# Cross-attention softmax: shift, exponential and row sums redistributed between VectorE and ScalarE

A Trainium2 kernel in raw Bass, reviewed for correctness before it was run.

## The reference

~~~python
import numpy as np
import jax
import jax.numpy as jnp
def _softmax(x, axis=-1):
    return jax.nn.softmax(x, axis=axis)
def _gelu(x):
    return jax.nn.gelu(x, approximate=True)
def _silu(x):
    return jax.nn.silu(x)
def _sigmoid(x):
    return jax.nn.sigmoid(x)
def _layernorm(x, axis=-1, eps=1e-05):
    m = jnp.mean(x, axis=axis, keepdims=True)
    v = jnp.var(x, axis=axis, keepdims=True)
    return (x - m) / jnp.sqrt(v + eps)
def _scatter_add(tgt, idx, src, axis=0):
    return tgt.at[idx].add(src)
def _segment_sum(src, seg, n):
    return jax.ops.segment_sum(src, seg, n)
kernel_name = 'mk_perceiver_d1_seqx_r2_2d3ca2'
def setup_inputs(seed: int=0):
    np.random.seed(seed)
    _w = jnp.asarray
    def _rec_inputs():
        import jax
        import jax.numpy as jnp
        _rk = jax.random.key(seed)
        x = -0.0002928 + 1 * jax.random.normal(jax.random.fold_in(_rk, 1), (64, 64, 512), jnp.float32)
        _lenS = 64 - jax.random.randint(jax.random.fold_in(_rk, 7), (64,), 0, max(1, 64 // 4) + 1, jnp.int32)
        _lenS2 = 512 - jax.random.randint(jax.random.fold_in(_rk, 8), (64,), 0, max(1, 512 // 4) + 1, jnp.int32)
        _ctx_1024P = jax.random.normal(jax.random.fold_in(_rk, 11), (64, 16, 512), jnp.float32)
        _ctx_1024c = jax.random.dirichlet(jax.random.fold_in(_rk, 511), 0.3 * jnp.ones((16,), jnp.float32), (64, 512))
        _ctx_1024t = jnp.einsum('bsk,bkd->bsd', _ctx_1024c, _ctx_1024P)
        _ctx_1024t = _ctx_1024t * jax.lax.rsqrt(jnp.mean(jnp.square(_ctx_1024t)) + 1e-12) * 0.953939
        ctx_1024 = -1.39393e-06 + 0.999914 * (_ctx_1024t + 0.3 * jax.random.normal(jax.random.fold_in(_rk, 611), (64, 512, 512), jnp.float32))
        _validS = jnp.arange(64)[None, :] < _lenS[:, None]
        _validS2 = jnp.arange(512)[None, :] < _lenS2[:, None]
        _causal = jnp.tril(jnp.ones((64, 64), dtype=bool))
        mask_1x1xSxS2_bk1 = jnp.broadcast_to(_validS2[0:1, None, None, :], (1, 1, 64, 512))
        return (x, ctx_1024, mask_1x1xSxS2_bk1)
    x, ctx_1024, mask_1x1xSxS2_bk1 = _rec_inputs()
    def _L0_xattn_setup():
        import jax, jax.numpy as jnp
        import numpy as np
        HEADS = 16
        D_MODEL = 512
        D_K = D_MODEL // HEADS
        B, S = (2, 1024)
        key = jax.random.key(seed)
        k = jax.random.split(key, 7)
        Q = jax.random.normal(k[0], (B, S, D_MODEL), dtype=jnp.float32)
        K = jax.random.normal(k[1], (B, S, D_MODEL), dtype=jnp.float32)
        V = jax.random.normal(k[2], (B, S, D_MODEL), dtype=jnp.float32)
        mask = jnp.triu(jnp.ones((S, S), dtype=bool), k=1)[None, None, :, :]
        scale = 1.0 / np.sqrt(D_MODEL)
        W_Q = jax.random.normal(k[3], (D_MODEL, D_MODEL), dtype=jnp.float32) * scale
        W_K = jax.random.normal(k[4], (D_MODEL, D_MODEL), dtype=jnp.float32) * scale
        W_V = jax.random.normal(k[5], (D_MODEL, D_MODEL), dtype=jnp.float32) * scale
        W_O = jax.random.normal(k[6], (D_MODEL, D_MODEL), dtype=jnp.float32) * scale
        return {'Q': Q, 'K': K, 'V': V, 'mask': mask, 'W_Q': W_Q, 'W_K': W_K, 'W_V': W_V, 'W_O': W_O}
    _L0_xattn_all = _L0_xattn_setup()
    _L0_xattn_in = {k: v for k, v in _L0_xattn_all.items() if k in ('W_Q', 'W_K', 'W_V', 'W_O')}
    del _L0_xattn_all
    def _L0_attn_setup():
        import jax, jax.numpy as jnp
        import numpy as np
        EMBED_DIM = 512
        NUM_HEADS = 16
        TOP_K = 64
        key = jax.random.key(seed)
        ks = jax.random.split(key, 9)
        B, S, E = (2, 1024, EMBED_DIM)
        sc = 1.0 / np.sqrt(E)
        inp = {'x': jax.random.normal(ks[0], (B, S, E), dtype=jnp.float32)}
        names = ['Wq', 'bq', 'Wk', 'bk', 'Wv', 'bv', 'Wo', 'bo']
        for i, n in enumerate(names):
            if n.startswith('W'):
                inp[n] = jax.random.normal(ks[i + 1], (E, E), dtype=jnp.float32) * sc
            else:
                inp[n] = jnp.zeros((E,), dtype=jnp.float32)
        return inp
    _L0_attn_all = _L0_attn_setup()
    _L0_attn_in = {k: v for k, v in _L0_attn_all.items() if k in ('Wq', 'bq', 'Wk', 'bk', 'Wv', 'bv', 'Wo', 'bo')}
    del _L0_attn_all
    def _L0_ffn_setup():
        import jax, jax.numpy as jnp
        import numpy as np
        EPS = 1e-05
        def _quantize(W):
            gamma = jnp.mean(jnp.abs(W))
            return jnp.clip(jnp.round(W / (gamma + EPS)), -1.0, 1.0)
        key = jax.random.key(seed)
        k_x, k_w1, k_b1, k_w2, k_b2 = jax.random.split(key, 5)
        n_embd = 512
        d_ff = 4 * n_embd
        B, S = (4, 2048)
        bound1 = 1.0 / np.sqrt(n_embd)
        bound2 = 1.0 / np.sqrt(d_ff)
        x = jax.random.normal(k_x, (B, S, n_embd), dtype=jnp.float32)
        W1 = jax.random.uniform(k_w1, (d_ff, n_embd), jnp.float32, -bound1, bound1)
        b1 = jax.random.uniform(k_b1, (d_ff,), jnp.float32, -bound1, bound1)
        W2 = jax.random.uniform(k_w2, (n_embd, d_ff), jnp.float32, -bound2, bound2)
        b2 = jax.random.uniform(k_b2, (n_embd,), jnp.float32, -bound2, bound2)
        return {'x': x, 'W1': W1, 'b1': b1, 'W2': W2, 'b2': b2}
    _L0_ffn_all = _L0_ffn_setup()
    _L0_ffn_in = {k: v for k, v in _L0_ffn_all.items() if k in ('W1', 'b1', 'W2', 'b2')}
    del _L0_ffn_all
    return {'x': x, 'ctx_1024': ctx_1024, 'mask_1x1xSxS2_bk1': mask_1x1xSxS2_bk1, 'L0_xattn_W_Q': _L0_xattn_in['W_Q'], 'L0_xattn_W_K': _L0_xattn_in['W_K'], 'L0_xattn_W_V': _L0_xattn_in['W_V'], 'L0_xattn_W_O': _L0_xattn_in['W_O'], 'L0_attn_Wq': _L0_attn_in['Wq'], 'L0_attn_bq': _L0_attn_in['bq'], 'L0_attn_Wk': _L0_attn_in['Wk'], 'L0_attn_bk': _L0_attn_in['bk'], 'L0_attn_Wv': _L0_attn_in['Wv'], 'L0_attn_bv': _L0_attn_in['bv'], 'L0_attn_Wo': _L0_attn_in['Wo'], 'L0_attn_bo': _L0_attn_in['bo'], 'L0_ffn_W1': _L0_ffn_in['W1'], 'L0_ffn_b1': _L0_ffn_in['b1'], 'L0_ffn_W2': _L0_ffn_in['W2'], 'L0_ffn_b2': _L0_ffn_in['b2']}
def reference(x, ctx_1024, mask_1x1xSxS2_bk1, L0_xattn_W_Q, L0_xattn_W_K, L0_xattn_W_V, L0_xattn_W_O, L0_attn_Wq, L0_attn_bq, L0_attn_Wk, L0_attn_bk, L0_attn_Wv, L0_attn_bv, L0_attn_Wo, L0_attn_bo, L0_ffn_W1, L0_ffn_b1, L0_ffn_W2, L0_ffn_b2):
    import jax
    import jax.numpy as jnp
    def _L0_xattn_ref(Q, K, V, mask, W_Q, W_K, W_V, W_O):
        import jax, jax.numpy as jnp
        import numpy as np
        HEADS = 16
        D_MODEL = 512
        D_K = D_MODEL // HEADS
        B, S = (2, 1024)
        q = Q @ W_Q.T
        k = K @ W_K.T
        v = V @ W_V.T
        def split(x):
            b, s, _ = x.shape
            return x.reshape(b, s, HEADS, D_K).transpose(0, 2, 1, 3)
        q, k, v = (split(q), split(k), split(v))
        e = jnp.einsum('bhqd,bhkd->bhqk', q, k) / jnp.sqrt(jnp.float32(D_K))
        e = jnp.where(mask, -jnp.inf, e)
        w = jax.nn.softmax(e, axis=-1)
        a = jnp.einsum('bhqk,bhkd->bhqd', w, v)
        b = a.shape[0]
        heads = a.transpose(0, 2, 1, 3).reshape(b, -1, D_MODEL)
        return heads @ W_O.T
    def _L0_attn_ref(x, Wq, bq, Wk, bk, Wv, bv, Wo, bo):
        import jax, jax.numpy as jnp
        import numpy as np
        EMBED_DIM = 512
        NUM_HEADS = 16
        TOP_K = 64
        B, S, E = x.shape
        H = NUM_HEADS
        D = E // H
        k = min(TOP_K, S)
        def proj(W, b):
            return (x @ W.T + b).reshape(B, S, H, D).transpose(0, 2, 1, 3)
        Q, K, V = (proj(Wq, bq), proj(Wk, bk), proj(Wv, bv))
        scores = jnp.einsum('bhqd,bhkd->bhqk', Q, K) / jnp.sqrt(jnp.float32(D))
        _, topi = jax.lax.top_k(scores, k)
        bb = jnp.arange(B)[:, None, None, None]
        hh = jnp.arange(H)[None, :, None, None]
        qq = jnp.arange(S)[None, None, :, None]
        sparse_mask = jnp.zeros_like(scores).at[bb, hh, qq, topi].set(1.0)
        attn = jax.nn.softmax(scores * sparse_mask, axis=-1)
        out = jnp.einsum('bhqk,bhkd->bhqd', attn, V)
        out = out.transpose(0, 2, 1, 3).reshape(B, S, E)
        return out @ Wo.T + bo
    def _L0_ffn_ref(x, W1, b1, W2, b2):
        import jax, jax.numpy as jnp
        import numpy as np
        EPS = 1e-05
        def _quantize(W):
            gamma = jnp.mean(jnp.abs(W))
            return jnp.clip(jnp.round(W / (gamma + EPS)), -1.0, 1.0)
        Wq1 = _quantize(W1)
        Wq2 = _quantize(W2)
        h = jax.nn.relu(jnp.einsum('bsd,fd->bsf', x, Wq1) + b1)
        out = jnp.einsum('bsf,df->bsd', h, Wq2) + b2
        return out
    x = x + _L0_xattn_ref(_layernorm(x, axis=-1), ctx_1024, ctx_1024, mask_1x1xSxS2_bk1, L0_xattn_W_Q, L0_xattn_W_K, L0_xattn_W_V, L0_xattn_W_O)
    x = x + _L0_attn_ref(_layernorm(x, axis=-1), L0_attn_Wq, L0_attn_bq, L0_attn_Wk, L0_attn_bk, L0_attn_Wv, L0_attn_bv, L0_attn_Wo, L0_attn_bo)
    x = x + _L0_ffn_ref(_layernorm(x, axis=-1), L0_ffn_W1, L0_ffn_b1, L0_ffn_W2, L0_ffn_b2)
    return x
_drawn_inputs = setup_inputs
def setup_inputs(seed=0):
    import zlib
    import numpy as np
    out = dict(_drawn_inputs(seed))
    spreads = {'L0_attn_bq': (0.0, 0.753),
     'L0_attn_bk': (0.0, 2.0),
     'L0_attn_bv': (0.0, 0.1),
     'L0_attn_bo': (0.0, 0.1)}
    factors = {'L0_ffn_b1': 44.529, 'L0_ffn_b2': 64.0}
    for name, (base, spread) in spreads.items():
        noise = np.random.default_rng([zlib.crc32(name.encode()), seed]).standard_normal(out[name].shape)
        drawn = base * np.exp(spread * noise) if base else spread * noise
        out[name] = jnp.asarray(drawn.astype(out[name].dtype))
    for name, factor in factors.items():
        out[name] = (out[name] * factor).astype(out[name].dtype)
    return out
~~~

## The kernel before

This version passed the check below.

Parts that the change does not touch are left out, as marked.

~~~python
from collections import namedtuple
from contextlib import ExitStack
import concourse.bass as bass
import concourse.mybir as mybir
F32 = mybir.dt.float32
F32R = mybir.dt.float32r
I32 = mybir.dt.int32
U8 = mybir.dt.uint8
ALU = mybir.AluOpType
ACT = mybir.ActivationFunctionType
AXIS = mybir.AxisListType
P = 128
BATCHES, SEQ, D, KEYS = 64, 64, 512, 512
HEADS = 16
DK = D // HEADS
DC = D // P
PAIRS = HEADS // 2
TOKENS = BATCHES * SEQ
FF = 4 * D
FC = FF // P
KEY_TILES = KEYS // P
SCORE_SCALE = float(DK) ** -0.5
MASKED = -1e30
LN_EPS = 1e-5
QUANT_EPS = 1e-5
# ... lines 26 to 69 left out
def build(nc, x, ctx, mask, w_cross, w_self, bq, bk, bv, bo, w1, b1, w2, b2,
          out):
    x1 = nc.dram_tensor("x1", (TOKENS, D), F32, kind="Internal").ap()
    x2 = nc.dram_tensor("x2", (TOKENS, D), F32, kind="Internal").ap()
    outer = ExitStack()
    with outer:
        def sem(name):
            return outer.enter_context(nc.semaphore(name))
        def sems(name):
            return [sem(f"{name}_{i}") for i in range(2)]
        def sb(stack, name, shape, dt=F32):
            return stack.enter_context(nc.sbuf_tensor(name, shape, dt))
        PJ = [outer.enter_context(nc.psum_tensor(f"project_{i}", [P, 512], F32)) for i in range(2)]
        S = outer.enter_context(nc.psum_tensor("scores", [P, 1024], F32))
        PT = outer.enter_context(nc.psum_tensor("probs_t_psum", [P, 1024], F32))
        PV = outer.enter_context(nc.psum_tensor("attended_t", [P, 2, 512], F32))
        YB = [S[:, 0:512], S[:, 512:1024], PT[:, 0:512], PT[:, 512:1024]]
        XB = [PV[:, 0, :], PV[:, 1, :]]
        ident = sb(outer, "ident", [P, P])
        ones = sb(outer, "ones", [P, P])
        minus_half = sb(outer, "minus_half", [P, 1])
        ln_eps = sb(outer, "ln_eps", [P, 1])
        flag_i = sb(outer, "only_last_tile", [1, 2], I32)
        stats = sb(outer, "ln_stats_buf", [P, 4, 6])
        stats_seen = sb(outer, "stats_seen", [1, 1])
        mean_var = sb(outer, "mean_var", [P, 4, 2])
        var_eps = sb(outer, "var_eps", [P, 4, 1])
        rstd = sb(outer, "rstd", [P, 4, 1])
        abs_sum = sb(outer, "abs_sum", [P, 2, FC])
        abs_total = sb(outer, "abs_total", [P, 2])
        thresh = sb(outer, "thresholds", [P, 2, 2])
        row_max = sb(outer, "row_max", [P, HEADS])
        exp_bias = sb(outer, "exp_bias", [P, 2, HEADS])
        row_sum = sb(outer, "row_sum", [P, HEADS])
        row_scale = sb(outer, "row_scale", [P, HEADS])
        bq_sb = sb(outer, "bq_sb", [P, DC])
        bk_sb = sb(outer, "bk_sb", [P, DC])
        b1_sb = sb(outer, "b1_sb", [P, FC])
        with ExitStack() as st:
            q_pad = sb(st, "q_pad", [P, DC, 2, 4, 2, SEQ])
            ck_t = sb(st, "cross_k_t", [P, 2, DC, 4, P])
            cx = sb(st, "cross_x", [P, 2, 2, D])
            cxn = sb(st, "cross_x_norm", [P, 2, D])
            cxt_hi = sb(st, "cross_xt_hi", [P, DC, 4 * SEQ], F32R)
            cxt_lo = sb(st, "cross_xt_lo", [P, DC, 4 * SEQ], F32R)
            c_sp = sb(st, "cross_scores_probs", [P, 2048])
            c_p = c_sp[:, 1024:2048]
            c_pt = sb(st, "cross_probs_t", [P, 1024])
            cw_hi = sb(st, "cross_w_hi", [P, 4, DC, D], F32R)
            cw_lo = sb(st, "cross_w_lo", [P, 4, DC, D], F32R)
            ctx_raw = sb(st, "ctx_raw", [P, 2, 4, DC, P])
            ctx_hi = sb(st, "ctx_hi", [P, 2, 4, DC, P], F32R)
            ctx_lo = sb(st, "ctx_lo", [P, 2, 4, DC, P], F32R)
            cv = sb(st, "cross_v", [P, 2, 4, D])
            cat_hi = sb(st, "cross_at_hi", [P, DC, P], F32R)
            cat_lo = sb(st, "cross_at_lo", [P, DC, P], F32R)
            mask_bias = sb(st, "mask_bias", [P, KEYS])
            counts = sb(st, "mask_counts", [P, 4])
            c_s2 = sb(st, "cross_scores_2", [P, 1024])
            c_s = [c_sp[:, 0:1024], c_s2[:]]
            mask_u8 = sb(st, "mask_u8", [P, KEYS], U8)
            mask_f = c_pt[:, 0:KEYS]
        with ExitStack() as st:
            w_raw = sb(st, "ff_w_raw", [P, 2, FC, 512])
        f_weights = ExitStack()
        outer.enter_context(f_weights)
        w1_q = sb(f_weights, "w1_ternary", [P, DC, FF], F32R)
        w2_q = sb(f_weights, "w2_ternary", [P, FC, D], F32R)
        with ExitStack() as st:
# ... lines 139 to 149 left out
            sxt_lo = sb(st, "self_xt_lo", [P, DC, 4 * SEQ], F32R)
            s_p = sb(st, "self_probs", [P, 1024])
            s_pt = sb(st, "self_probs_t", [P, 1024])
            sat_hi = sb(st, "self_at_hi", [P, DC, P], F32R)
# ... lines 154 to 182 left out
        class Phase:
            def __init__(self, name):
                s = lambda n: sem(f"{name}_{n}")
                self.x_in = [s(f"x_in_{i}") for i in range(2)]
                self.stats = s("stats")
# ... lines 188 to 197 left out
                self.s_free = s("s_free")
                self.s_max = s("s_max")
                self.s_bias = s("s_bias")
                self.s_shifted = s("s_shifted")
                self.p_ready = s("p_ready")
                self.p_sum = s("p_sum")
                self.p_scale = s("p_scale")
                self.p_norm = s("p_norm")
                self.pt_full = s("pt_full")
# ... lines 207 to 210 left out
        C = Phase("cross")
# ... lines 212 to 214 left out
        G = Phase("self")
# ... lines 216 to 249 left out
        W_ORDER = (1, 0, 2, 3)
        c_stages = [cv[:, 0].rearrange("p j d -> p (j d)"), cv[:, 1].rearrange("p j d -> p (j d)"),
                    ck_t[:, 1].rearrange("p c j k -> p (c j k)"), c_sp[:]]
        flat_w = lambda t, n: t[:, n].rearrange("p c d -> p (c d)")
        def load_cross_w(e, n):
            e.dma_start(c_stages[n], w_cross[W_ORDER[n]]).then_inc(w_in[n], 16)
        def cross_w_hi(e, n):
            e.wait_ge(w_in[n], 16)
            nc.scalar.activation(flat_w(cw_hi, W_ORDER[n]), c_stages[n], ACT.Copy) \
                .then_inc(w_hi_ready, 1)
        def cross_w_lo(e, n):
            e.wait_ge(w_hi_ready, n + 1)
            nc.vector.tensor_tensor(flat_w(cw_lo, W_ORDER[n]), c_stages[n],
                                    flat_w(cw_hi, W_ORDER[n]).bitcast(F32), ALU.subtract) \
                .then_inc(w_lo_ready, 1)
        def load_self_w(e, n):
            e.dma_start(s_stages[n], w_self[n]).then_inc(sw_in[n], 16)
        def self_w_hi(e, n):
            e.wait_ge(sw_in[n], 16)
            nc.scalar.activation(flat_w(sw_hi, n), s_stages[n], ACT.Copy).then_inc(sw_hi_ready, 1)
        def self_w_lo(e, n):
            e.wait_ge(sw_hi_ready, n + 1)
            nc.vector.tensor_tensor(flat_w(sw_lo, n), s_stages[n],
                                    flat_w(sw_hi, n).bitcast(F32), ALU.subtract) \
                .then_inc(sw_lo_ready, 1)
        def row_bias(e, ph, n, buf, groups, scores_in):
            nc.vector.reduce_max(row_max[:, 0:groups], scores_in, AXIS.X).then_inc(ph.s_max, 1)
            wait(e, ph.s_max, n(1))
            nc.vector.tensor_scalar(exp_bias[:, buf, 0:groups], row_max[:, 0:groups], -SCORE_SCALE, None,
                                    ALU.mult).then_inc(ph.s_bias, 1)
        def exponentials_of(e, ph, n, buf, groups, scores_in, probs):
            wait(e, ph.s_bias, n(1))
            width = 1024 // groups
            for g in range(groups):
                cols = slice(g * width, g * width + width)
                last = nc.scalar.activation(probs[:, cols], scores_in[:, cols], ACT.Exp,
                                            bias=exp_bias[:, buf, g:g + 1], scale=SCORE_SCALE,
                                            accum_out=row_sum[:, g:g + 1])
            last.then_inc(ph.p_ready, 1)
        def divide_by_sums(e, ph, n, groups, probs):
            wait(e, ph.p_ready, n(1))
            nc.vector.reciprocal(row_scale[:, 0:groups], row_sum[:, 0:groups]) \
                .then_inc(ph.p_scale, 1)
            wait(e, ph.p_scale, n(1))
            width = 1024 // groups
            p = probs.rearrange("p (g k) -> p g k", g=groups)
            nc.vector.tensor_tensor(
                p, p, row_scale[:, 0:groups].unsqueeze(2).to_broadcast([P, groups, width]),
                ALU.mult).then_inc(ph.p_norm, 1)
        S_UNITS, NT = TOKENS // (4 * SEQ), 2
        s_x1 = x1.rearrange("(u t p) d -> u t p d", t=NT, p=P)
        s_x2 = x2.rearrange("(u t p) d -> u t p d", t=NT, p=P)
        def load_self_x(e, v):
            wait(e, G.xn, total(v, NT, -NT))
            wait(e, G.res, total(v, NT, -NT))
            for t in range(NT):
                e.dma_start(sx[:, parity(v), t, :], s_x1[number(v), t]) \
                    .then_inc(G.x_in[parity(v)], 16)
        def self_ln_statistics(e, v):
            wait(e, G.x_in[parity(v)], total_of_parity(v, 16 * NT, 16 * NT))
            for t in range(NT):
                nc.vector.bn_stats(stats[:, t, :], sx[:, parity(v), t, :]).then_inc(G.stats, 1)
        def self_ln_normalise(e, v):
            for t in range(NT):
                nc.vector.bn_aggr(mean_var[:, t, :], stats[:, t, :]).then_inc(G.agg, 1)
            for t in range(NT):
                wait(e, G.rstd, total(v, NT, t + 1))
                nc.vector.tensor_scalar(sxn[:, t, :], sx[:, parity(v), t, :],
                                        mean_var[:, t, 0:1], rstd[:, t, :],
                                        ALU.subtract, ALU.mult).then_inc(G.xn, 1)
        class Cross:
            def __init__(self, kt):
                self.kt, self.b = kt, 4 // kt
                self.units = BATCHES // self.b
                self.tokens = self.b * SEQ
# ... lines 325 to 335 left out
                self.ctx = (ctx.rearrange("(u b) k p n -> u b k p n", b=self.b)[:, :, 3]
                            if kt == 1 else ctx)
                self.attended_t = lambda t: PV[:, t, 0:DC * self.tp].rearrange("p (c s) -> p c s", c=DC)
                self.tile_of = (lambda q: q // 2) if two else (lambda q: 0)
        def cross_sync(e, K):
            def load_ctx(v):
# ... lines 342 to 349 left out
            def step(u, kind):
# ... lines 351 to 357 left out
                else:
# ... lines 359 to 368 left out
                    for dst, src in ((bv_sb, bv), (bo_sb, bo)):
                        e.dma_start(dst[:], src.unsqueeze(0).to_broadcast([P, D])) \
                            .then_inc(self_bias_in, 16)
                for t in range(K.nt):
# ... lines 373 to 388 left out
        def cross_pe(e, K):
# ... lines 390 to 393 left out
            def k_proj(u, v, m):
                bank = begin(u, f"K{m}")
                if m == 0:
                    wait(e, ctx_lo_ready, total(v, 1, 1))
                w = slice(m * P, m * P + P)
                split_products(e, PJ[bank][:], [
                    (cw_hi[:, 1, c, w], cw_lo[:, 1, c, w],
# ... lines 401 to 415 left out
            def q_proj(u, n):
# ... lines 417 to 421 left out
                for i in range(2):
                    w = slice((2 * n + i) * P, (2 * n + i + 1) * P)
                    last = split_products(e, PJ[bank][:, 256 * i:256 * i + K.tokens], [
                        (cw_hi[:, 0, c, w], cw_lo[:, 0, c, w],
                         cxt_hi[:, c, 0:K.tokens], cxt_lo[:, c, 0:K.tokens]) for c in range(DC)])
                last.then_inc(C.pj_full[bank], 1)
            def scores(u, q):
                wait(e, C.s_free, total(u, 4, q))
                n = K.kt * P
                for i in range(PAIRS // K.kt):
                    pair = i if K.kt == 1 else q * (PAIRS // K.kt) + i
                    batch = q if K.kt == 1 else 0
                    keys = (ck_t[:, parity(u), pair // 2, q, :] if K.kt == 1 else
                            ck_t[:, parity(u), pair // 2, :, :].rearrange("p j k -> p (j k)"))
                    last = nc.tensor.matmul(
# ... lines 437 to 440 left out
            def transposes(u, q):
                wait(e, C.pt_ready, total(u, 4, q))
                wait(e, C.p_norm, total(u, 4, q + 1))
                for i in range(8):
                    last = nc.tensor.transpose(PT[:, i * P:i * P + P], c_p[:, i * P:i * P + P],
                                               ident[:])
                last.then_inc(C.pt_full, 1)
            def attend(u, q):
# ... lines 449 to 451 left out
                wait(e, C.pt_ready, total(u, 4, q + 1))
                for i in range(HEADS // K.kt):
                    head = i if K.kt == 1 else q * (HEADS // K.kt) + i
                    rows = slice(DK * (head % 4), DK * (head % 4) + DK)
                    col = (head // 4) * K.tp + (SEQ * (q % 2) if K.kt == 1 else 0)
                    for k in range(K.kt):
                        at = ((i // 2) * K.kt + k) * P + SEQ * (head % 2)
                        last = nc.tensor.matmul(
                            PV[rows, t, col:col + SEQ],
                            cv[:, parity(u), q if K.kt == 1 else k, DK * head:DK * head + DK],
                            c_pt[:, at:at + SEQ], start=(k == 0), stop=(k == K.kt - 1))
                last.then_inc(C.pv_done, 1)
            def o_proj(u, t, kind):
# ... lines 465 to 539 left out
        def cross_act(e, K):
# ... lines 541 to 544 left out
            def keys_out(u, v, m):
                bank = full(u, f"K{m}")
                nc.scalar.activation(ck_t[:, parity(v), m, :, :].rearrange("p j k -> p (j k)"),
                                     PJ[bank][:], ACT.Copy).then_inc(C.pj_free[bank], 1)
            def x_hi(u, v, t):
                bank = full(u, f"X{t}")
                nc.scalar.activation(
                    cxt_hi[:, :, t * P:t * P + K.tp],
                    PJ[bank][:].rearrange("p (c s) -> p c s", c=DC)[:, :, 0:K.tp],
                    ACT.Copy).then_inc(C.xt_hi, 1)
            def a_hi(u, t):
                wait(e, C.pv_done, total(u, 4, 4 // K.nt * (t + 1)))
                nc.scalar.activation(cat_hi[:, :, 0:K.tp], K.attended_t(t), ACT.Copy) \
                    .then_inc(C.at_hi, 1)
            def queries_out(u, n):
                bank = full(u, f"Q{n}")
                chunks = PJ[bank][:].rearrange("p (i b s) -> p i b s", i=2, s=SEQ)
                for r in range(4):
                    rows = slice(DK * r, DK * r + DK)
                    last = nc.scalar.activation(
                        q_pad[rows, 2 * n:2 * n + 2, r // 2, 0:K.b, r % 2, :],
                        chunks[rows, :, 0:K.b, :], ACT.Copy)
                last.then_inc(C.pj_free[bank], 1)
            def exponentials(u, q):
                exponentials_of(e, C, lambda k: total(u, 4, q + k), q % 2, PAIRS // K.kt, c_s[q % 2],
                                c_p)
            def probs_t_out(u, q):
                wait(e, C.pt_full, total(u, 4, q + 1))
                wait(e, C.pv_done, total(u, 4, q))
                nc.scalar.activation(c_pt[:], PT[:], ACT.Copy).then_inc(C.pt_ready, 1)
            def split_ctx(v):
                wait(e, ctx_in[parity(v)], total_of_parity(v, 64, 64))
                nc.scalar.activation(ctx_hi[:, parity(v)].rearrange("p j c k -> p (j c k)"),
                                     ctx_raw[:, parity(v)].rearrange("p j c k -> p (j c k)"),
                                     ACT.Copy).then_inc(ctx_hi_ready, 1)
            def step(u, kind):
                more, ahead = kind != "last", kind == "full"
                v = later(u, 1)
                exponentials(u, 0)
                if more:
                    keys_out(u, v, 0)
                    keys_out(u, v, 1)
                probs_t_out(u, 0)
                exponentials(u, 1)
                if more:
                    keys_out(u, v, 2)
                    keys_out(u, v, 3)
                probs_t_out(u, 1)
                if more:
                    for t in range(K.nt):
# ... lines 595 to 630 left out
        def cross_dve(e, K):
# ... lines 632 to 640 left out
            def ln_normalise(v):
# ... lines 642 to 644 left out
                for t in range(K.nt):
                    wait(e, C.rstd, total(v, K.nt, t + 1))
                    nc.vector.tensor_scalar(cxn[0:K.tp, t, :], cx[0:K.tp, parity(v), t, :],
                                            mean_var[0:K.tp, t, 0:1], rstd[0:K.tp, t, :],
                                            ALU.subtract, ALU.mult).then_inc(C.xn, 1)
            def x_lo(u, v, t):
                bank = full(u, f"X{t}")
                wait(e, C.xt_hi, total(v, K.nt, t + 1))
                nc.vector.tensor_tensor(
                    cxt_lo[:, :, t * P:t * P + K.tp],
                    PJ[bank][:].rearrange("p (c s) -> p c s", c=DC)[:, :, 0:K.tp],
                    cxt_hi[:, :, t * P:t * P + K.tp].bitcast(F32),
                    ALU.subtract).then_inc(C.pj_free[bank], 1)
            def a_lo(u, t):
                wait(e, C.at_hi, total(u, K.nt, t + 1))
                nc.vector.tensor_tensor(cat_lo[:, :, 0:K.tp], K.attended_t(t),
                                        cat_hi[:, :, 0:K.tp].bitcast(F32),
                                        ALU.subtract).then_inc(C.at_lo, 1)
            def values_out(u, v, j):
                bank = full(u, f"V{j}")
                nc.vector.tensor_copy(cv[:, parity(v), j, :], PJ[bank][:]) \
                    .then_inc(C.pj_free[bank], 1)
            groups, n_keys = PAIRS // K.kt, K.kt * P
            def maxima(u, q):
                rows = lambda a: a[:].rearrange("p (g k) -> p g k", g=groups)
                wait(e, C.s_full, total(u, 4, q + 1))
                nc.vector.tensor_tensor(
                    rows(c_s[q % 2]), rows(S),
                    mask_bias[:, KEYS - n_keys:KEYS].unsqueeze(1).to_broadcast([P, groups, n_keys]),
                    ALU.add).then_inc(C.s_free, 1)
                wait(e, C.s_free, total(u, 4, q + 1))
                row_bias(e, C, lambda k: total(u, 4, q + k), q % 2, groups, rows(c_s[q % 2]))
            def divide(u, q):
                divide_by_sums(e, C, lambda k: total(u, 4, q + k), groups, c_p)
            def residual(u, t, kind):
                bank = full(u, f"O{t}", kind)
                nc.vector.tensor_tensor(cx[0:K.tp, parity(u), t, :], PJ[bank][0:K.tp, :],
                                        cx[0:K.tp, parity(u), t, :], ALU.add) \
                    .then_inc(C.pj_free[bank], 1)
            def split_ctx(v):
                wait(e, ctx_hi_ready, total(v, 1, 1))
                flat = lambda a: a[:, parity(v)].rearrange("p j c k -> p (j c k)")
                nc.vector.tensor_tensor(flat(ctx_lo), flat(ctx_raw), flat(ctx_hi).bitcast(F32),
                                        ALU.subtract).then_inc(ctx_lo_ready, 1)
            def step(u, kind):
                more, ahead = kind != "last", kind == "full"
                v = later(u, 1)
                maxima(u, 0)
                if not is_unit(u, 0):
                    residual(later(u, -1), K.nt - 1, "last_but_one" if kind == "last" else "full")
                if not more:
                    maxima(u, 1)
                divide(u, 0)
                if more:
                    maxima(u, 1)
                    ln_statistics(v)
                    wait(e, C.stats, total(v, K.nt, K.nt))
                    nc.vector.tensor_copy(stats_seen[:], stats[0:1, 0, 0:1])
# ... lines 703 to 758 left out
            run_steps(e, K.units, step)
        def rstd_of(e, agg, eps, done, v, per, rows):
            for t in range(per):
                wait(e, agg, total(v, per, t + 1))
                e.tensor_tensor(var_eps[0:rows, t, :], mean_var[0:rows, t, 1:2], ln_eps[0:rows, :],
                                ALU.add).then_inc(eps, 1)
                wait(e, eps, total(v, per, t + 1))
                e.tensor_tensor(rstd[0:rows, t, :], var_eps[0:rows, t, :], minus_half[0:rows, :],
                                ALU.pow).then_inc(done, 1)
        def cross_pool(e, K):
# ... lines 769 to 774 left out
        F_UNITS, FT, LEAD = TOKENS // (4 * P), 4, 2
        f_x2 = x2.rearrange("(u t p) d -> u t p d", t=FT, p=P)
        f_out = out.rearrange("(u t p) d -> u t p d", t=FT, p=P)
        W_SUMS = PV[:, 0, 0:2]
# ... lines 779 to 787 left out
        def ff_ln_normalise(e, v, t):
            wait(e, f_rstd, total(v, FT, t + 1))
            wait(e, xb_full, total(v, FT, t - 1))
            nc.vector.tensor_scalar(fxn[:, t % 2, :], fx[:, parity(v), t, :],
                                    mean_var[:, t, 0:1], rstd[:, t, :],
                                    ALU.subtract, ALU.mult).then_inc(f_xn, 1)
        def ff_x_transpose(e, v, t):
            wait(e, xb_free, total(v, FT, t - 1))
# ... lines 796 to 805 left out
        def ff_x_lo(e, v, t):
            wait(e, fxt_hi_ready, total(v, FT, t + 1))
            nc.vector.tensor_tensor(fxt_lo[parity(v)][:, :, t * P:t * P + P],
                                    XB[t % 2].rearrange("p (c s) -> p c s", c=DC),
                                    fxt_hi[parity(v)][:, :, t * P:t * P + P].bitcast(F32),
                                    ALU.subtract).then_inc(xb_free, 1)
        LAST_TILE, ALL_TILES = Cross(1), Cross(KEY_TILES)
        block = outer.enter_context(nc.Block())
        s_full_uses = ["Q0", "Q1", "K0", "K1", "V0", "V1", "X0", "O0", "X1", "O1"]
        SB = Banks(["X0", "X1", "Q0", "Q1", "K0", "K1", "V0", "V1", "Y0", "Y1"], s_full_uses,
                   [n for n in s_full_uses if n[0] != "X"], [n for n in s_full_uses if n[0] == "O"])
        by_batch = lambda a: a[:].rearrange("p c (b s) -> p b c s", s=SEQ)
        s_attended_t = lambda t: (PV[:, :, 256 * t:256 * t + 256]
                                  .rearrange("p b (c s) -> p b c s", s=SEQ))
        SLOT = [(pair % 2) * 4 + pair // 2 for pair in range(PAIRS)]
        def self_sync(e):
            def step(u, kind):
                if kind == "full":
                    load_self_x(e, later(u, 2))
                elif kind == "last":
                    bank, before = SB.at(later(u, -1), "V1", "last_but_one")
                    wait(e, G.pj_free[bank], before + 1)
                    for i in range(2):
                        e.wait_ge(G.stored[i], 16 * NT * (S_UNITS // 2 - 1))
                    e.dma_start(b2_sb[:], b2.unsqueeze(0).to_broadcast([P, D])) \
                        .then_inc(ff_bias_in, 16)
                    for n in range(2):
# ... lines 833 to 849 left out
        def self_pe(e):
# ... lines 851 to 876 left out
            def scores(u, t):
                wait(e, G.s_shifted, total(u, NT, t))
                for c in range(DC):
                    for b in range(2):
# ... lines 881 to 916 left out
            def step(u, kind):
# ... lines 918 to 930 left out
                if more:
                    qk_proj(u, "K0", 1, kind, lambda: attend_waits(u, 0))
                else:
                    attend_waits(u, 0)
# ... lines 935 to 939 left out
                if more:
                    v_proj(u, 1, kind, lambda: attend_waits(u, 1))
                    if kind == "full":
                        x_transpose(u, later(u, 2), 0)
# ... lines 944 to 975 left out
        def self_act(e):
# ... lines 977 to 990 left out
            def qk_out(u, v, name, kind="full"):
                bank = full(u, name, kind)
                n = int(name[1])
                dst, bias = (sq_t, bq_sb) if name[0] == "Q" else (sk_t, bk_sb)
                for i in range(2):
                    last = nc.scalar.activation(
                        dst[:, parity(v), 2 * n + i, :, :].rearrange("p b s -> p (b s)"),
                        PJ[bank][:, 256 * i:256 * i + 256], ACT.Identity,
                        bias=bias[:, 2 * n + i:2 * n + i + 1])
                last.then_inc(G.pj_free[bank], 1)
            def exponentials(u, t):
                wait(e, G.s_shifted, total(u, NT, t + 1))
                nc.scalar.activation(s_p[:], s_d[:], ACT.Exp, scale=SCORE_SCALE) \
                    .then_inc(G.p_ready, 1)
            def probs_t_out(u, t):
                wait(e, G.pt_full, total(u, NT, t + 1))
                wait(e, G.pv_done, total(u, NT, t))
                nc.scalar.activation(s_pt[:], PT[:], ACT.Copy).then_inc(G.pt_ready, 1)
            def magnitudes(u, first, last):
# ... lines 1010 to 1014 left out
                for n in range(first, last):
                    wait(e, fw_summed, w * FC + n)
                    nc.scalar.activation(f_scratch[:], w_raw[:, w, n, :], ACT.Abs,
                                         accum_out=abs_sum[:, w, n:n + 1]).then_inc(fw_summed, 1)
            def step(u, kind):
                v, more = later(u, 1), kind != "last"
# ... lines 1021 to 1054 left out
        def self_dve(e):
# ... lines 1056 to 1059 left out
            def x_lo(u, v, t, name=None):
                bank = full(u, name or f"X{t}")
                wait(e, G.xt_hi, total(v, NT, t + 1))
                nc.vector.tensor_tensor(sxt_lo[:, :, t * P:t * P + P],
                                        PJ[bank][:].rearrange("p (c s) -> p c s", c=DC),
                                        sxt_hi[:, :, t * P:t * P + P].bitcast(F32),
                                        ALU.subtract).then_inc(G.pj_free[bank], 1)
            def a_hi(u):
                wait(e, G.pv_done, total(u, NT, 1))
                nc.vector.tensor_copy(by_batch(sat_hi), s_attended_t(0)).then_inc(G.at_hi, 1)
            def a_lo(u, t):
                wait(e, G.at_hi, total(u, NT, t + 1))
                nc.vector.tensor_tensor(by_batch(sat_lo), s_attended_t(t),
                                        by_batch(sat_hi).bitcast(F32), ALU.subtract) \
                    .then_inc(G.at_lo, 1)
            def keys_out(u, v, kind="full"):
                bank = full(u, "K1", kind)
                for i in range(2):
                    last = nc.vector.tensor_scalar(
                        sk_t[:, parity(v), 2 + i, :, :].rearrange("p b s -> p (b s)"),
                        PJ[bank][:, 256 * i:256 * i + 256], bk_sb[:, 2 + i:3 + i], None, ALU.add)
                last.then_inc(G.pj_free[bank], 1)
            def values_out(u, v, t, kind="full"):
                bank = full(u, f"V{t}", kind)
                nc.vector.tensor_tensor(sv[:, parity(v), t, :], PJ[bank][:], bv_sb[:],
                                        ALU.add).then_inc(G.pj_free[bank], 1)
            def maxima(u, t):
                rows = lambda a: a[:].rearrange("p (g k) -> p g k", g=HEADS)
                wait(e, G.s_full, total(u, NT, t + 1))
                nc.vector.reduce_max(row_max[:], rows(S), AXIS.X).then_inc(G.s_max, 1)
                wait(e, G.s_max, total(u, NT, t + 1))
                nc.vector.tensor_tensor(rows(s_d), rows(S),
                                        row_max[:].unsqueeze(2).to_broadcast([P, HEADS, SEQ]),
                                        ALU.subtract).then_inc(G.s_shifted, 1)
            def divide(u, t):
                wait(e, G.p_ready, total(u, NT, t + 1))
                nc.vector.reduce_sum(row_sum[:], s_p[:].rearrange("p (g k) -> p g k", g=HEADS), AXIS.X) \
                    .then_inc(G.p_sum, 1)
                wait(e, G.p_sum, total(u, NT, t + 1))
                divide_by_sums(e, G, lambda k: total(u, NT, t + k), HEADS, s_p[:])
            def residual(u, t, kind):
                bank = full(u, f"O{t}", kind)
                if t == 0:
                    wait(e, G.res, total(u, NT, NT))
                nc.vector.tensor_tensor(sres[:, parity(u), t, :], PJ[bank][:],
                                        sres[:, parity(u), t, :], ALU.add) \
                    .then_inc(G.pj_free[bank], 1)
            def ternary(k, waits):
                for w in range(2):
                    wait(e, fw_ready, waits(w))
                    nc.vector.tensor_scalar(f_scratch[:], w_raw[:, w, k, :], thresh[:, 1, w:w + 1],
                                            None, ALU.is_lt).then_inc(fw_neg, 1)
                    wait(e, fw_neg, waits(w + 1))
                    nc.vector.scalar_tensor_tensor(flat_q[w][:, k, :], w_raw[:, w, k, :],
                                                   thresh[:, 0, w:w + 1],
                                                   f_scratch[:], ALU.is_gt, ALU.subtract) \
                        .then_inc(fw_ready, 1)
            def make_ternary(k):
                ternary(k, lambda n: 2 * k + n)
            def step(u, kind):
                v, more, w = later(u, 1), kind != "last", later(u, 2)
                maxima(u, 0)
                if not is_unit(u, 0):
                    residual(later(u, -1), 1, "last_but_one" if kind == "last" else "full")
# ... lines 1124 to 1148 left out
                if kind == "full" and not (isinstance(u.half, int)):
                    ternary(number(u) - 2, lambda n: total(u, 2, n - 4))
                if kind == "last_but_one":
                    make_ternary(S_UNITS - 1)
# ... lines 1153 to 1159 left out
                if is_unit(u, 1):
                    e.wait_ge(fw_summed, 2 * FC)
                    nc.vector.reduce_sum(abs_total[:], abs_sum[:], AXIS.X).then_inc(fw_abs, 1)
                    e.wait_ge(fw_total, 1)
                    nc.vector.tensor_scalar(thresh[:, 0, :], W_SUMS, 0.5 / (D * FF),
                                            0.5 * QUANT_EPS, ALU.mult, ALU.add) \
                        .then_inc(fw_thresh, 1)
                    e.wait_ge(fw_thresh, 1)
                    nc.vector.tensor_scalar(thresh[:, 1, :], thresh[:, 0, :], -1.0, None, ALU.mult) \
                        .then_inc(fw_thresh, 1)
                    e.wait_ge(fw_thresh, 2)
# ... lines 1171 to 1222 left out
        def ff_pe(e):
            def hidden(v, m):
                wait(e, h_relu, total(v, FC, m - 1))
                if m == 0:
                    wait(e, xb_free, total(v, FT, FT))
                cols = slice(m * P, m * P + P)
                for c in range(DC):
                    for x_t in (fxt_hi, fxt_lo):
                        last = nc.tensor.matmul(PJ[m % 2][:], w1_q[:, c, cols],
                                                x_t[parity(v)][:, c, :],
                                                start=(c == 0 and x_t is fxt_hi),
                                                stop=(c == DC - 1 and x_t is fxt_lo))
                last.then_inc(h_full, 1)
            def contract(u, m):
                wait(e, h_lo_ready, total(u, FC, m + 1))
                for t in range(FT):
                    if m == 0:
                        wait(e, y_new[t], total(u, 1))
                    rows = slice(t * P, t * P + P)
                    nc.tensor.matmul(YB[t], h_hi[:, m % 4, rows], w2_q[:, m, :],
                                     start=(m == 0), stop=False)
                    last = nc.tensor.matmul(YB[t], h_lo[:, m % 4, rows], w2_q[:, m, :],
                                            start=False, stop=(m == FC - 1))
                    if m == FC - 1:
# ... lines 1247 to 1267 left out
        def ff_act(e):
            def relu(v, m):
                wait(e, h_full, total(v, FC, m + 1))
                wait(e, h_lo_ready, total(v, FC, m - 1))
                nc.scalar.activation(h_raw[:, m % 2, :], PJ[m % 2][:], ACT.Relu,
                                     bias=b1_sb[:, m:m + 1]).then_inc(h_relu, 1)
            def step(u, kind):
                v, more = later(u, 1), kind != "last"
# ... lines 1276 to 1289 left out
        def ff_dve(e):
            def split_hidden(v, m):
# ... lines 1292 to 1294 left out
                nc.vector.tensor_tensor(h_lo[:, m % 4, :], h_raw[:, m % 2, :],
                                        h_hi[:, m % 4, :].bitcast(F32),
                                        ALU.subtract).then_inc(h_lo_ready, 1)
            def step(u, kind):
                v, more = later(u, 1), kind != "last"
# ... lines 1300 to 1382 left out
        def _(e):
# ... lines 1384 to 1386 left out
            nc.vector.reduce_sum(counts[:, 0:1], mask_f, AXIS.X)
            nc.vector.reduce_sum(counts[:, 1:2], mask_f[:, 0:KEYS - P], AXIS.X).then_inc(mask_step, 1)
            e.wait_ge(mask_step, 2)
            nc.vector.tensor_scalar(counts[:, 2:3], counts[:, 0:1], -1.0, float(KEYS),
                                    ALU.mult, ALU.add).then_inc(mask_step, 1)
            e.wait_ge(mask_step, 3)
            nc.vector.reciprocal(counts[:, 3:4], counts[:, 2:3]).then_inc(mask_step, 1)
            e.wait_ge(mask_step, 4)
            nc.vector.tensor_scalar(counts[:, 2:3], counts[:, 3:4], 0.0, None, ALU.mult) \
                .then_inc(mask_step, 1)
            e.wait_ge(mask_step, 5)
            nc.vector.tensor_scalar(mask_bias[:], mask_f, MASKED, counts[:, 2:3],
                                    ALU.mult, ALU.add).then_inc(mask_step, 1)
            e.wait_ge(mask_counted, 1)
            nc.vector.tensor_scalar(flag_i[0:1, 0:1], S[0:1, 0:1], float(P * (KEYS - P)), None,
# ... lines 1402 to 1422 left out
def kernel(x, ctx_1024, mask_1x1xSxS2_bk1, L0_xattn_W_Q, L0_xattn_W_K, L0_xattn_W_V, L0_xattn_W_O,
# ... lines 1424 to 1449 left out
    args = [nc.dram_tensor(f"in_{n}", v.shape, mybir.dt.from_np(v.dtype), kind="ExternalInput").ap()
            for n, v in arrays.items()]
    out = nc.dram_tensor("out", (TOKENS, D), F32, kind="ExternalOutput").ap()
# ... lines 1453 to 1456 left out
~~~

## The change

The cross-attention softmax is brought into the form that the self-attention phase already uses. VectorE adds the mask, takes each row group's maximum and subtracts it in place, so ScalarE needs one 1024-column exponential per quarter instead of one per head pair with its own bias and accumulator. VectorE then sums the exponentials, takes reciprocals and normalises. The small statistics get cross-only buffers, doubled by quarter parity, and `divide_by_sums` receives its sums and scales as arguments.

~~~diff
--- before.py
+++ after.py
@@ -98,9 +98,11 @@
         abs_sum = sb(outer, "abs_sum", [P, 2, FC])
         abs_total = sb(outer, "abs_total", [P, 2])
         thresh = sb(outer, "thresholds", [P, 2, 2])
         row_max = sb(outer, "row_max", [P, HEADS])
-        exp_bias = sb(outer, "exp_bias", [P, 2, HEADS])
+        c_row_max = sb(outer, "cross_row_max", [P, 2, PAIRS])
+        c_row_sum = sb(outer, "cross_row_sum", [P, 2, PAIRS])
+        c_row_scale = sb(outer, "cross_row_scale", [P, 2, PAIRS])
         row_sum = sb(outer, "row_sum", [P, HEADS])
         row_scale = sb(outer, "row_scale", [P, HEADS])
         bq_sb = sb(outer, "bq_sb", [P, DC])
         bk_sb = sb(outer, "bk_sb", [P, DC])
@@ -271,31 +273,15 @@
             e.wait_ge(sw_hi_ready, n + 1)
             nc.vector.tensor_tensor(flat_w(sw_lo, n), s_stages[n],
                                     flat_w(sw_hi, n).bitcast(F32), ALU.subtract) \
                 .then_inc(sw_lo_ready, 1)
-        def row_bias(e, ph, n, buf, groups, scores_in):
-            nc.vector.reduce_max(row_max[:, 0:groups], scores_in, AXIS.X).then_inc(ph.s_max, 1)
-            wait(e, ph.s_max, n(1))
-            nc.vector.tensor_scalar(exp_bias[:, buf, 0:groups], row_max[:, 0:groups], -SCORE_SCALE, None,
-                                    ALU.mult).then_inc(ph.s_bias, 1)
-        def exponentials_of(e, ph, n, buf, groups, scores_in, probs):
-            wait(e, ph.s_bias, n(1))
-            width = 1024 // groups
-            for g in range(groups):
-                cols = slice(g * width, g * width + width)
-                last = nc.scalar.activation(probs[:, cols], scores_in[:, cols], ACT.Exp,
-                                            bias=exp_bias[:, buf, g:g + 1], scale=SCORE_SCALE,
-                                            accum_out=row_sum[:, g:g + 1])
-            last.then_inc(ph.p_ready, 1)
-        def divide_by_sums(e, ph, n, groups, probs):
-            wait(e, ph.p_ready, n(1))
-            nc.vector.reciprocal(row_scale[:, 0:groups], row_sum[:, 0:groups]) \
-                .then_inc(ph.p_scale, 1)
+        def divide_by_sums(e, ph, n, groups, sums, scale, probs):
+            nc.vector.reciprocal(scale, sums).then_inc(ph.p_scale, 1)
             wait(e, ph.p_scale, n(1))
             width = 1024 // groups
             p = probs.rearrange("p (g k) -> p g k", g=groups)
             nc.vector.tensor_tensor(
-                p, p, row_scale[:, 0:groups].unsqueeze(2).to_broadcast([P, groups, width]),
+                p, p, scale.unsqueeze(2).to_broadcast([P, groups, width]),
                 ALU.mult).then_inc(ph.p_norm, 1)
         S_UNITS, NT = TOKENS // (4 * SEQ), 2
         s_x1 = x1.rearrange("(u t p) d -> u t p d", t=NT, p=P)
         s_x2 = x2.rearrange("(u t p) d -> u t p d", t=NT, p=P)
@@ -565,10 +551,11 @@
                         q_pad[rows, 2 * n:2 * n + 2, r // 2, 0:K.b, r % 2, :],
                         chunks[rows, :, 0:K.b, :], ACT.Copy)
                 last.then_inc(C.pj_free[bank], 1)
             def exponentials(u, q):
-                exponentials_of(e, C, lambda k: total(u, 4, q + k), q % 2, PAIRS // K.kt, c_s[q % 2],
-                                c_p)
+                wait(e, C.s_shifted, total(u, 4, q + 1))
+                nc.scalar.activation(c_p, c_s[q % 2], ACT.Exp, scale=SCORE_SCALE) \
+                    .then_inc(C.p_ready, 1)
             def probs_t_out(u, q):
                 wait(e, C.pt_full, total(u, 4, q + 1))
                 wait(e, C.pv_done, total(u, 4, q))
                 nc.scalar.activation(c_pt[:], PT[:], ACT.Copy).then_inc(C.pt_ready, 1)
@@ -672,11 +659,23 @@
                     rows(c_s[q % 2]), rows(S),
                     mask_bias[:, KEYS - n_keys:KEYS].unsqueeze(1).to_broadcast([P, groups, n_keys]),
                     ALU.add).then_inc(C.s_free, 1)
                 wait(e, C.s_free, total(u, 4, q + 1))
-                row_bias(e, C, lambda k: total(u, 4, q + k), q % 2, groups, rows(c_s[q % 2]))
+                nc.vector.reduce_max(c_row_max[:, q % 2, 0:groups], rows(c_s[q % 2]), AXIS.X) \
+                    .then_inc(C.s_max, 1)
+                wait(e, C.s_max, total(u, 4, q + 1))
+                nc.vector.tensor_tensor(
+                    rows(c_s[q % 2]), rows(c_s[q % 2]),
+                    c_row_max[:, q % 2, 0:groups].unsqueeze(2).to_broadcast([P, groups, n_keys]),
+                    ALU.subtract).then_inc(C.s_shifted, 1)
             def divide(u, q):
-                divide_by_sums(e, C, lambda k: total(u, 4, q + k), groups, c_p)
+                wait(e, C.p_ready, total(u, 4, q + 1))
+                nc.vector.reduce_sum(c_row_sum[:, q % 2, 0:groups],
+                                     c_p.rearrange("p (g k) -> p g k", g=groups), AXIS.X) \
+                    .then_inc(C.p_sum, 1)
+                wait(e, C.p_sum, total(u, 4, q + 1))
+                divide_by_sums(e, C, lambda k: total(u, 4, q + k), groups,
+                               c_row_sum[:, q % 2, 0:groups], c_row_scale[:, q % 2, 0:groups], c_p)
             def residual(u, t, kind):
                 bank = full(u, f"O{t}", kind)
                 nc.vector.tensor_tensor(cx[0:K.tp, parity(u), t, :], PJ[bank][0:K.tp, :],
                                         cx[0:K.tp, parity(u), t, :], ALU.add) \
@@ -1095,9 +1094,10 @@
                 wait(e, G.p_ready, total(u, NT, t + 1))
                 nc.vector.reduce_sum(row_sum[:], s_p[:].rearrange("p (g k) -> p g k", g=HEADS), AXIS.X) \
                     .then_inc(G.p_sum, 1)
                 wait(e, G.p_sum, total(u, NT, t + 1))
-                divide_by_sums(e, G, lambda k: total(u, NT, t + k), HEADS, s_p[:])
+                divide_by_sums(e, G, lambda k: total(u, NT, t + k), HEADS, row_sum[:], row_scale[:],
+                               s_p[:])
             def residual(u, t, kind):
                 bank = full(u, f"O{t}", kind)
                 if t == 0:
                     wait(e, G.res, total(u, NT, NT))
~~~

## The check

The check is the build for the chip, then a run in the instruction-level simulator with its race detector on. The run must end, and the outputs must be finite and agree with the reference within bounds. The ways it can end:

A. it passes
B. a data race: two accesses to the same memory (SBUF, PSUM or DRAM) that nothing orders, a PSUM bank conflict among them
C. a semaphore race: a wait that different increments can meet, or an increment or clear that is not ordered with a wait and can change what the wait sees
D. deadlock or hang: instructions wait on each other for ever, whether the build finds the cycle, the simulator stops, or the run times out
E. NaN or inf turns up in an output or on the way
F. wrong values: finite, but they differ from the reference by more than the check allows
G. a read of memory that was never written or still holds another tile's data, or an access out of bounds
H. the build refuses the kernel: no space, an operand or instruction that the hardware rules do not allow, or a check of the builder such as low-precision accumulation
I. the chip stops the program with an error

## The review, before the run

**Score buffers `c_s[q % 2]`.** VectorE writes the masked scores and waits on `C.s_free` at `total(u, 4, q + 1)`. It then runs `reduce_max`, waits on `C.s_max`, and subtracts in place. The read-after-write and the write-after-read between these three instructions are therefore both closed by semaphores. ScalarE reads only after `wait(e, C.s_shifted, total(u, 4, q + 1))`, which the subtract raises once per quarter. Quarter q+2 reuses the buffer, and `divide(u, q)` stands before it on VectorE and waits on `C.p_ready`. In the last step `maxima(u, 1)` moves ahead of `divide(u, 0)`, but it uses the other parity.

**Scores in PSUM.** In the cross quarters `S` is still read only by the mask add, which still raises `s_free`. PE's `wait(e, C.s_free, total(u, 4, q))` is unchanged, and the subtract does not touch `S`.

**Probabilities `c_p`.** There is one buffer.
- The order is exponential, `p_ready`, `reduce_sum`, `p_sum`, reciprocal, `p_scale`, multiply, `p_norm`, transposes, `pt_full`.
- ScalarE calls `probs_t_out(u, 0)`, which waits on `pt_full`, before `exponentials(u, 1)`, so the next exponential cannot overwrite live data.
- The new `reduce_sum` finishes before the in-place multiply through the `p_sum` wait.
- `c_s[0]` and `c_p` share `c_sp`, but in disjoint column halves.

**Small buffers.**
- `c_row_max` is read by the subtract. Its reuse two quarters later follows `s_shifted`, the exponential and `p_ready`.
- `c_row_sum` is read by the reciprocal, which is waited on through `p_scale`.
- `c_row_scale` is read by the multiply. Its reuse follows `p_norm`, the transposes, `pt_full`, the next exponential and its `p_ready`.
- The self phase keeps `row_max`, `row_sum` and `row_scale` to itself.

**Semaphore counts.** `s_free`, `s_max`, `s_shifted`, `p_ready`, `p_sum`, `p_scale` and `p_norm` each rise once per quarter, four per unit, and every wait but PE's on `s_free`, at `total(u, 4, q)`, uses `total(u, 4, q + 1)`. With 16 units they end at 64, with 64 units at 256. `Phase` already creates `s_shifted` and `p_sum` for the cross phase. `s_bias` loses its only incrementer and its only visible waiter together.

**The wait removed from `divide_by_sums`.** Both callers now wait on `p_ready` before `reduce_sum`. The self caller already did, so nothing is lost there.

**Deadlock.** The dependency graph keeps its shape: VectorE to ScalarE through `s_shifted` instead of `s_bias`, and back through `p_ready`. `maxima` gains no wait on another engine.

**Shapes.** With `kt == 1` there are 8 groups of 128 keys; with `kt == 4`, 2 groups of 512. Both fill 1024 columns and fit `[P, 2, PAIRS]`. `unsqueeze(2).to_broadcast` on a strided slice is the form used before. The exponential without a bias matches the self phase's call. All operands are fp32.

**Space.** Outer buffers lose 128 bytes per partition and gain 192, net +64. The cross tensors sum to about 202.5 KiB and the outer ones to under 2 KiB, against roughly 208 KiB usable according to the Trainium skill's page "SBUF — State Buffer". Later stacks shift together, so the aliasing of `w_raw` with the ternary weights is kept. The self stack is partly hidden and may be close to the limit.

**Numerics.** An unmasked score becomes `(s - max) * scale`, at most 0. A masked one stays near -1e30, scales to about -1.8e29, and its exponential is 0. Each group's largest term is 1, so the sum is at least 1. `min(TOP_K, S)` is 64 with 64 keys, so no top-k selection can flip on rounding.

**Least trust.** The tail of the cross `step` in `cross_dve` is not shown. The reuse of `c_s` across units needs each `divide` to stand before the second-next `maxima`. The earlier version needed the same order for the same buffers, and the calls are unchanged.

A 0.91, B 0.03, C 0.01, D 0.015, E 0.005, F 0.01, G 0.005, H 0.01, I 0.005.

Forecast: A

## The result

The version passed the check. It also gave the right result on a Trainium2 chip.

## Why

The change replaces one cross-engine link with another of the same count. ScalarE used to wait on `C.s_bias`; it now waits on `wait(e, C.s_shifted, total(u, 4, q + 1))`. The subtract raises `s_shifted` once per quarter, as the bias multiply raised `s_bias`. `Phase` already creates `s_shifted` and `p_sum`, so no semaphore is added.

**The in-place subtract.** It writes `rows(c_s[q % 2])`, which `reduce_max` has just read. `wait(e, C.s_max, total(u, 4, q + 1))` orders both the maximum it needs and the earlier read of the scores. Had the increment stayed on the subtract but ScalarE kept waiting on `s_bias`, nothing would raise that semaphore and ScalarE would wait for ever (not run).

**Reuse of the scores.** Quarter q+2 writes the same buffer. For quarter 2, `divide(u, 0)` comes earlier on VectorE and waits on `C.p_ready`, which the exponential raises after reading `c_s[0]`. `maxima(u, 1)` runs ahead of `divide(u, 0)` only when `more` is false, and it uses the other buffer.

**The small buffers.** In that last step the maxima of quarter 1 are written before VectorE has waited on anything that follows quarter 0's subtract except its own later instructions. The index `q % 2` in `c_row_max[:, q % 2, 0:groups]` puts them elsewhere, so no order is needed. Whether a single buffer would have been flagged was not run.

**The probabilities.** `c_p` now has one more reader. `reduce_sum` waits on `p_ready`, and `wait(e, C.p_sum, total(u, 4, q + 1))` stands before the reciprocal and so before the in-place multiply. In the printed part of ScalarE's step the next exponential comes after `probs_t_out`, which waits on `C.pt_full`; the transposes behind that wait on `C.p_norm`. Without the `p_sum` wait, the reciprocal would read a sum that nothing shows to be finished. The Trainium skill's page "VectorE: DVE Perf Modes" says that VectorE's own order does not make such a read safe.

**The wait taken out of the helper.** `divide_by_sums` no longer waits on `p_ready`. The cross caller gained that wait and the self caller already had it.

**Numbers.** The new form computes exp of (s − max)·scale where the old computed exp of s·scale − max·scale. Every group's largest shifted score is 0, so its sum is at least 1. A masked score stays near −1e30 and its exponential is 0.

**Space.** 128 bytes per partition go and 192 come. The build accepted the result.

**What is not settled.** Two instances exist, `Cross(1)` and `Cross(KEY_TILES)`. The drawn lengths are at least 384, and the mask covers the valid keys, so the first three key tiles are always fully masked. If `flag_i` selects as its name `only_last_tile` says, the checked run took `Cross(1)`, and the path with 2 groups of 512 was built but not run. No run with a wait left out is shown, so which waits are strictly needed is not shown either.

## On a chip

Here the chip run also gave the right result, and every new dependent pair within a quarter has a semaphore wait between its two instructions; the order across units lies partly in lines that are left out.

## The review in hindsight

The forecast was right. The deciding step was following `c_p` round its whole circle, "exponential, `p_ready`, `reduce_sum`, `p_sum`, reciprocal, `p_scale`, multiply, `p_norm`, transposes, `pt_full`", and then noting that `probs_t_out(u, 0)` precedes `exponentials(u, 1)`. That closes the one buffer that gained a reader and has no second copy. Checking both callers of `divide_by_sums` for the removed wait closed the other likely slip.

One real gap: "With 16 units they end at 64, with 64 units at 256" counts both instances but does not say that the inputs appear to select only one. `_lenS2` subtracts at most 128 from 512, so the first 384 keys are always masked, and the 64-unit form probably never ran. That does not change the forecast, but it limits what the pass proves.

## What to carry to other kernels

When a stage moves from one engine to another, list for each buffer its new readers and writers and find the wait that closes each pair, in-place updates included. When a wait leaves a shared helper, check every caller for its replacement. Check that each semaphore that loses its increment loses its waiters too, and that the new one rises as often as the waits count. Where a flag picks one of several instances at run time, ask which one the inputs select before taking a pass as proof for all.
